# A change to a kernel

A Trainium2 kernel in Tile for eight cores. Each change is traced through the code before it is run; then its result is given, and at the end why.

## The inputs

The reference program's inputs, by name, type and shape, before any split over the cores:

~~~text
x: bfloat16 [128, 64, 128]
ctx_1024: bfloat16 [128, 64, 128]
L0_attn_Wq: bfloat16 [128, 1024]
L0_attn_bq: bfloat16 [1024]
L0_attn_Wk: bfloat16 [128, 1024]
L0_attn_bk: bfloat16 [1024]
L0_attn_Wv: bfloat16 [128, 1024]
L0_attn_bv: bfloat16 [1024]
L0_attn_Wproj: bfloat16 [1024, 128]
L0_attn_bproj: bfloat16 [128]
L0_attn_wq_feat: bfloat16 [64, 32]
L0_attn_wk_feat: bfloat16 [64, 32]
L0_xattn_Wq: bfloat16 [128, 128]
L0_xattn_bq: bfloat16 [128]
L0_xattn_Wk: bfloat16 [128, 128]
L0_xattn_bk: bfloat16 [128]
L0_xattn_Wv: bfloat16 [128, 128]
L0_xattn_bv: bfloat16 [128]
L0_xattn_Wo: bfloat16 [128, 128]
L0_xattn_bo: bfloat16 [128]
L0_ffn_W_fc: bfloat16 [512, 128]
L0_ffn_ln_w: bfloat16 [512]
L0_ffn_ln_b: bfloat16 [512]
L0_ffn_W_proj: bfloat16 [128, 512]
~~~

## The kernel

This version passes the check below.

~~~python
from functools import cache
import ml_dtypes
import numpy as np
from concourse import mybir
from concourse.libnrt import (PhysicalAddress, get_dma_mask_from_physical, logical_to_physical_core_id)
F32 = mybir.dt.float32
BF = mybir.dt.bfloat16
ACT = mybir.ActivationFunctionType
ALU = mybir.AluOpType
AX = mybir.AxisListType
_C = ("core_a", "core_b", "hbm")
def input_shard_spec():
    return {"x": (_C, None, None), "ctx_1024": (_C, None, None)}
@cache
def _routes():
    res = []
    for par in (0, 1):
        phys = [logical_to_physical_core_id(lg, par, trn_type="TRN2") for lg in range(128)]
        m = {}
        for lg, ph in enumerate(phys):
            c = lg - lg % 8
            tot = sum(bin(get_dma_mask_from_physical(phys[c + r], phys[c])).count("1") for r in range(1, 8))
            m[ph] = (lg % 8, PhysicalAddress.from_phys(phys[c]), get_dma_mask_from_physical(ph, phys[c]), tot)
        res.append(m)
    return res
def _tables():
    p = np.arange(128)
    cols = {}
    cols["idn"] = np.eye(128)
    cols["cen"] = np.eye(128) - 1.0 / 128
    cols["par2"] = (p[:, None] // 64 == np.arange(2)[None])
    cols["jh"] = (p[:, None] // 8 % 4 == np.arange(4)[None])
    cols["jm"] = -1.0 * (p[:, None] % 4 == np.arange(4)[None])
    cols["tm"] = -1e-6 * (p[:, None] // 16 == np.arange(4)[None])
    cols["mh"] = -0.5 * np.ones((128, 4))
    g = np.arange(16)
    cols["hm"] = ((np.arange(4)[:, None] == g[None] // 4)[None] & (p[:, None, None] // 32 == g[None, None] % 4)).reshape(128, 64)
    c = np.arange(8)
    cols["vm"] = (g[None, None] == (2 * c[None, :] + p[:, None] // 64)[:, :, None]).reshape(128, 128)
    cols["hb"] = (p[:, None] // 8 == g[None])
    cols["hh"] = (p[:, None] // 8 == p[None] // 8)
    cols["sel"] = (p[:, None, None] % 32 == (2 * np.arange(2)[:, None] + np.arange(128)[None] // 64)[None]).reshape(128, 256)
    off, o = {}, 0
    for k, v in cols.items():
        off[k] = (o, o + v.shape[1])
        o += v.shape[1]
    tab = np.concatenate([v.astype(np.float32) for v in cols.values()], axis=1).astype(ml_dtypes.bfloat16)
    return tab, off
def kernel(tc, ins, outs):
    nc = tc.nc
    out = outs[0]
    NOSYNC = mybir.DependencyInfo(mybir.DependencyClass.NoSync, mybir.DependencyReason.DATA)
    V, S, P, T = nc.vector, nc.scalar, nc.gpsimd, nc.tensor
    from contextlib import ExitStack
    with ExitStack() as st:
        cst = st.enter_context(tc.sbuf_pool(name="cst", bufs=1))
        big = st.enter_context(tc.sbuf_pool(name="big", bufs=1))
        hp = st.enter_context(tc.sbuf_pool(name="hp", bufs=2))
        up = st.enter_context(tc.sbuf_pool(name="up", bufs=4))
        psp = [st.enter_context(tc.psum_pool(name=f"psp{i}", bufs=n)) for i, n in enumerate((3, 3, 2))]
        cur = [0]
        chain = {}
        def ps(shape=(128, 512), dt=F32, pool=None):
            return psp[cur[0] if pool is None else pool].tile(list(shape), dt, tag="ps", name="ps")
        def dep(a, b):
            tc.add_manual_dep(a, b.name, NOSYNC, reason="order")
        def mm(key, o, l, r, start=True, stop=True, chk=False):
            i = T.matmul(o, lhsT=l, rhs=r, start=start, stop=stop, skip_group_check=chk)
            i = i.ins
            if key is not None:
                k = id(key)
                if k in chain:
                    dep(i, chain[k][1])
                chain[k] = (key, i)
            return i
        def tr(o, i, idn):
            return T.transpose(o, i, idn)
        blk = tc.block(name="main", schedule_with_timeline_sim=True)
        blk.__enter__()
        S.preload_act_table_set("natural_log_exp_and_others")
        xin = ins["x"][:, :, :].rearrange("b s d -> (b s) d")
        cin = ins["ctx_1024"][:, :, :].rearrange("b s d -> (b s) d")
        x_nat = big.tile([128, 8, 128], BF, name="x_nat")
        c_nat = big.tile([128, 8, 128], BF, name="c_nat")
        wk_n = big.tile([128, 1024], BF, name="wk_n")
        wq_n = big.tile([128, 1024], BF, name="wq_n")
        wv_n = big.tile([128, 1024], BF, name="wv_n")
        wp_n = big.tile([128, 8, 128], BF, name="wp_n")
        rows = cst.tile([64, 128], BF, name="rows")
        rows2 = cst.tile([64, 128], BF, name="rows2")
        wf = cst.tile([128, 2, 32], BF, name="wf")
        xw = big.tile([128, 4, 128], BF, name="xw")
        wfc = big.tile([128, 4, 128], BF, name="wfc")
        wpr = big.tile([128, 512], BF, name="wpr")
        tab_np, off = _tables()
        NT = tab_np.shape[1]
        tab_d = nc.inline_tensor(tab_np, name="tab_d")
        tab = cst.tile([128, NT], BF, name="tab")
        cut = off["hh"][0]
        xv = xin.rearrange("(t p) d -> p t d", p=128)
        R_BQ, R_BK, R_XQ, R_XK, R_BV, R_BP, R_XV, R_XO, R_LW, R_LB, NR = 0, 8, 16, 17, 18, 26, 27, 28, 29, 33, 37
        P.memset(rows[:], 0.0)
        P.memset(rows2[:], 0.0)
        def rowload(eng, nm, r0, n):
            eng.dma_start(out=(rows if r0 < R_BV else rows2)[r0:r0 + n, :], in_=ins[nm][:].rearrange("(r f) -> r f", r=n))
        nc.sync.dma_start(out=wk_n[:], in_=ins["L0_attn_Wk"][:, :])
        nc.scalar.dma_start(out=tab[:, 0:cut], in_=tab_d[:, 0:cut])
        for qi, nm in ((1, "L0_attn_wk_feat"), (0, "L0_attn_wq_feat")):
            for j in range(2):
                P.dma_start(out=wf[64 * j:64 * j + 64, qi, :], in_=ins[nm][:, :])
        nc.sync.dma_start(out=x_nat[:], in_=xv)
        nc.scalar.dma_start(out=wq_n[:], in_=ins["L0_attn_Wq"][:, :])
        nc.sync.dma_start(out=c_nat[:], in_=cin.rearrange("(t p) d -> p t d", p=128))
        rowload(nc.scalar, "L0_attn_bq", R_BQ, 8)
        rowload(nc.scalar, "L0_attn_bk", R_BK, 8)
        for i, nm in enumerate(("L0_xattn_Wq", "L0_xattn_Wk", "L0_xattn_Wv", "L0_xattn_Wo")):
            nc.sync.dma_start(out=xw[:, i, :], in_=ins[nm][:, :])
        rowload(nc.scalar, "L0_xattn_bq", R_XQ, 1)
        rowload(nc.scalar, "L0_xattn_bk", R_XK, 1)
        nc.sync.dma_start(out=tab[:, cut:NT], in_=tab_d[:, cut:NT])
        nc.sync.dma_start(out=wv_n[:], in_=ins["L0_attn_Wv"][:, :])
        nc.sync.dma_start(out=wp_n[:], in_=ins["L0_attn_Wproj"][:, :].rearrange("(c p) d -> p c d", p=128))
        rowload(nc.sync, "L0_attn_bv", R_BV, 8)
        rowload(nc.sync, "L0_attn_bproj", R_BP, 1)
        rowload(nc.sync, "L0_xattn_bv", R_XV, 1)
        rowload(nc.sync, "L0_xattn_bo", R_XO, 1)
        nc.sync.dma_start(out=wfc[:], in_=ins["L0_ffn_W_fc"][:, :].rearrange("(c p) d -> p c d", p=128))
        nc.sync.dma_start(out=wpr[:], in_=ins["L0_ffn_W_proj"][:, :])
        rowload(nc.sync, "L0_ffn_ln_w", R_LW, 4)
        rowload(nc.sync, "L0_ffn_ln_b", R_LB, 4)
        def tb(nm):
            return tab[:, off[nm][0]:off[nm][1]]
        E = cst.tile([64, 4, 4, 128], BF, name="E")
        P.tensor_copy(out=E[:].rearrange("k t g (j f) -> k (t g j) f", f=32),
                      in_=tab[0:64, 0:64].unsqueeze(2).to_broadcast([64, 64, 32]))
        idn, cen, par2 = tb("idn"), tb("cen"), tb("par2")
        hm = tb("hm").rearrange("p (g h) -> p g h", g=4)
        vm, hb, hh = tb("vm").rearrange("p (c h) -> p c h", c=8), tb("hb"), tb("hh")
        sel = tb("sel").rearrange("p (a m) -> p a m", a=2)
        f0, f1 = off["jh"][0], off["mh"][1]
        tabf = cst.tile([128, f1 - f0], F32, name="tabf")
        V.tensor_copy(out=tabf[:], in_=tab[:, f0:f1])
        jh, jm, tm, mhalf = (tabf[:, off[k][0] - f0:off[k][1] - f0] for k in ("jh", "jm", "tm", "mh"))
        EB = cst.tile([128, 4, 128], BF, name="EB")
        P.memset(EB[:], 0.0)
        BO = cst.tile([128, 128], BF, name="BO")
        P.memset(BO[:], 0.0)
        L0 = cst.tile([128, 128], BF, name="L0")
        P.memset(L0[:], 0.0)
        P.memset(L0[0:1, :], 1.0)
        bvbd = big.tile([128, 8, 65], BF, name="bvbd")
        onesc = cst.tile([128, 128], BF, name="onesc")
        P.memset(onesc[:], -1.0)
        ones32 = cst.tile([128, 128], F32, name="ones32")
        P.memset(ones32[:], 1.0)
        RT, mx = [], []
        for H in range(2):
            r_ = cst.tile([128, 128], BF, name=f"RT{H}")
            P.memset(r_[64:128, :], 1.0)
            RT.append(r_)
            m_ = cst.tile([128, 4, 4, 32], BF, name=f"mx{H}")
            P.memset(m_[:], 0.0)
            mx.append(m_)
        vaug = big.tile([128, 16, 8, 9], BF, name="vaug")
        P.memset(vaug[:], 1.0)
        wc = big.tile([128, 4, 130], BF, name="wc")
        P.memset(wc[:], 1.0)
        PARTS = [(0, 0, 4), (1, 0, 2), (1, 2, 2)]
        z3s = {}
        for k, n in (((0, 0), 4), ((1, 0), 2), ((1, 2), 2)):
            z3s[k] = big.tile([128, n, 129], F32, name=f"z3_{k[0]}{k[1]}")
            P.memset(z3s[k][:, :, 128:129], 128e-5 ** 0.5)
        epsc = cst.tile([128, 1], F32, name="epsc")
        P.memset(epsc[:], 1e-5)
        every = [big.tile([128, 7, 128 * n], BF, name=f"every{i}") for i, (_, _, n) in enumerate(PARTS)]
        dni, ksi = [], []
        late, lastpow = [None], [None]
        def evac(o, i, on):
            i = (S.copy if on == "S" else V.tensor_copy)(out=o, in_=i)
            if on == "V":
                late[0] = i.ins
        def trans8(src_of, n=8):
            p = ps((128, n, 128), BF)
            for i in range(n):
                tr(p[:, i, :], src_of(i), idn)
            return p
        xT = big.tile([128, 1024], BF, name="xT")
        wT = {}
        def wtrans(nm, wn):
            p = trans8(lambda i: wn[:, 128 * i:128 * i + 128])
            w = big.tile([128, 8, 128], BF, name="wT" + nm)
            (S.copy if nm == "v" else V.tensor_copy)(out=w[:], in_=p[:])
            wT[nm] = w
        def xtrans(H):
            p = trans8(lambda i: x_nat[:, 4 * H + i, :], 4)
            (V.tensor_copy if H else S.copy)(out=xT[:].rearrange("d (t p) -> d t p", t=8)[:, 4 * H:4 * H + 4], in_=p[:])
        wkf = big.tile([128, 512], BF, name="wkf")
        wqf = big.tile([128, 512], BF, name="wqf")
        def fold(nm, qi, dst):
            for j in range(2):
                p = ps((128, 8, 32))
                sl = slice(64 * j, 64 * j + 64)
                for c in range(8):
                    mm(None, p[:, c, :], wT[nm][sl, c, :], wf[sl, qi, :])
                (V.tensor_copy if j else S.copy)(out=dst[:].rearrange("d (c j f) -> d j c f", c=8, j=2)[:, j], in_=p[:])
        cols = cst.tile([128, 64], F32, name="cols")
        colb = cst.tile([128, 64], BF, name="colb")
        bqk = cst.tile([128, 4], F32, name="bqk")
        bqi = []
        cq = cst.tile([128, 64], BF, name="cq")
        xqk = cst.tile([128, 2], F32, name="xqk")
        def rowcols():
            p = ps((128, 64), BF)
            tr(p[:], rows[:], idn[0:64, 0:64])
            V.tensor_copy(out=xqk[:], in_=p[:, R_XQ:R_XK + 1])
            V.tensor_copy(out=cq[:], in_=p[:])
        def qkbias():
            p = ps()
            for c in range(8):
                for j in range(2):
                    i = 2 * (c % 2) + j
                    sl = slice(64 * j, 64 * j + 64)
                    o = p[32 * i:32 * i + 32, c // 2:c // 2 + 1]
                    mm(p, o, wf[sl, 0, :], cq[sl, R_BQ + c:R_BQ + c + 1], True, False)
                    mm(p, o, wf[sl, 1, :], cq[sl, R_BK + c:R_BK + c + 1], False, True)
            bqi.append(V.tensor_copy(out=bqk[:], in_=p[:, 0:4]).ins)
        def smallcols():
            p = ps((128, 64), BF)
            tr(p[:], rows2[:], idn[0:64, 0:64])
            V.tensor_copy(out=cols[:], in_=p[:])
            V.tensor_copy(out=colb[:], in_=p[:])
        Mh = big.tile([128, 16, 128], BF, name="Mh")
        bvi = []
        def mprep():
            wpm = cst.tile([128, 8], F32, name="wpm")
            dep(V.tensor_reduce(out=wpm[:], in_=wp_n[:], axis=AX.X, op=ALU.add).ins, dni[0])
            P.tensor_scalar(out=wpm[:], in0=wpm[:], scalar1=1.0 / 128, scalar2=None, op0=ALU.mult)
            wp_c = big.tile([128, 8, 128], BF, name="wp_c")
            bvi.append(P.tensor_tensor(out=wp_c[:], in0=wp_n[:], in1=wpm[:].unsqueeze(2).to_broadcast([128, 8, 128]),
                                          op=ALU.subtract).ins)
            return wp_c
        def mprep2(wp_c):
            for j in range(2):
                for hf in range(2):
                    p = ps((128, 4, 128))
                    for i in range(4):
                        c = 4 * hf + i
                        mm(None, p[:, i, :], wT["v"][64 * j:64 * j + 64, c, :], wp_c[64 * j:64 * j + 64, c, :])
                    dst = Mh[:].rearrange("d (c j) o -> d j c o", j=2)[:, j, 4 * hf:4 * hf + 4, :]
                    (V.tensor_copy if hf else S.copy)(out=dst, in_=p[:])
        def bprep(wp_c):
            P.tensor_tensor(out=bvbd[:, :, 0:64].rearrange("p c (t h) -> p c t h", t=4),
                            in0=colb[:, R_BV:R_BV + 8].unsqueeze(2).unsqueeze(3).to_broadcast([128, 8, 4, 16]),
                            in1=vm.unsqueeze(2).to_broadcast([128, 8, 4, 16]), op=ALU.mult)
            P.tensor_copy(out=bvbd[:, :, 64], in_=colb[:, R_BV:R_BV + 8])
            p = ps()
            for c in range(8):
                mm(p, p[0:65, 0:128], bvbd[:, c, :], wp_c[:, c, :], c == 0, c == 7, True)
            mm(p, p[64:65, 0:128], colb[:, R_BP:R_BP + 1], cen, False, True, True)
            V.tensor_tensor(out=EB[0:64], in0=p[0:64, 0:128].unsqueeze(1).to_broadcast([64, 4, 128]),
                            in1=tm[0:64].unsqueeze(2).to_broadcast([64, 4, 128]), op=ALU.mult)
            S.copy(out=EB[64:65], in_=p[64:65, 0:128].unsqueeze(1).to_broadcast([1, 4, 128]))
        xwT = big.tile([128, 4, 128], BF, name="xwT")
        cT = big.tile([128, 1024], BF, name="cT")
        KT = big.tile([128, 16, 64], BF, name="KT")
        Kbd = big.tile([128, 16, 4, 64], BF, name="Kbd")
        WQ, WK, WV, WO = range(4)
        bq_s = cst.tile([128, 1], F32, name="bq_s")
        sm = 8.0 ** -0.5
        def xprep():
            p = trans8(lambda i: xw[:, i, :], 3)
            V.tensor_copy(out=xwT[:, 0:3, :], in_=p[:])
        def xprep_o():
            p = ps()
            mm(None, p[:, 0:128], xw[:, WO, :], cen)
            V.tensor_copy(out=xwT[:, WO, :], in_=p[:, 0:128])
        def cprep():
            p = trans8(lambda i: c_nat[:, i, :])
            V.tensor_copy(out=cT[:].rearrange("d (t p) -> d t p", t=8), in_=p[:])
        def kproj():
            for hf in range(2):
                p = ps()
                mm(None, p[:], xwT[:, WK, :], cT[:, 512 * hf:512 * hf + 512])
                S.activation(out=KT[:, 8 * hf:8 * hf + 8, :].rearrange("p b k -> p (b k)"), in_=p[:], func=ACT.Identity,
                             bias=xqk[:, 1:2], scale=1.0)
        flag = cst.tile([1, 1], mybir.dt.int32, name="flag")
        qb = cst.tile([1, 1], F32, name="qb")
        def gram():
            p = ps()
            mm(None, p[:, 0:128], xwT[:, WQ, :], xwT[:, WQ, :])
            gm = cst.tile([128, 128], F32, name="gm")
            st2 = cst.tile([128, 2], F32, name="st2")
            V.tensor_tensor(out=gm[:], in0=p[:, 0:128], in1=hh, op=ALU.mult)
            V.tensor_reduce(out=st2[:, 0:1], in_=gm[:], axis=AX.X, op=ALU.add, apply_absolute_value=True)
            V.tensor_tensor(out=st2[:, 1:2], in0=xqk[:, 0:1], in1=xqk[:, 0:1], op=ALU.mult)
            st2b = cst.tile([128, 2], BF, name="st2b")
            V.tensor_scalar(out=st2b[:], in0=st2[:], scalar1=1.01, scalar2=None, op0=ALU.mult)
            return st2b
        def gram2(st2b):
            p = ps((128, 2, 128))
            for i in range(2):
                mm(None, p[0:1, i, :], st2b[:, i:i + 1], idn)
            m2 = cst.tile([1, 2], F32, name="mq2")
            V.tensor_reduce(out=m2[:], in_=p[0:1], axis=AX.X, op=ALU.max)
            V.tensor_scalar(out=qb[:], in0=m2[:, 0:1], scalar1=143.0 / 88.0, scalar2=m2[:, 1:2], op0=ALU.mult, op1=ALU.add)
        def scorebound():
            ksq = cst.tile([128, 1024], BF, name="ksq")
            kt = KT[:].rearrange("p b k -> p (b k)")
            for hf in range(2):
                sl = slice(512 * hf, 512 * hf + 512)
                ki = V.tensor_tensor(out=ksq[:, sl], in0=kt[:, sl], in1=kt[:, sl], op=ALU.mult)
            dep(ksi[0], ki.ins)
            p = ps((128, 8, 16))
            for t in range(8):
                mm(None, p[:, t, :], ksq[:, 128 * t:128 * t + 128], hb)
            st1 = cst.tile([128, 1], F32, name="st1")
            st1b = cst.tile([128, 1], BF, name="st1b")
            V.tensor_reduce(out=st1[:], in_=p[:].rearrange("p t h -> p (t h)"), axis=AX.X, op=ALU.max)
            V.tensor_scalar(out=st1b[:], in0=st1[:], scalar1=1.01, scalar2=None, op0=ALU.mult)
            return st1b
        def scorebound2(st1b):
            p = ps()
            mm(None, p[0:1, 0:128], st1b[:], idn)
            m1 = cst.tile([1, 1], F32, name="mk1")
            V.tensor_reduce(out=m1[:], in_=p[0:1, 0:128], axis=AX.X, op=ALU.max)
            (V.tensor_scalar(out=flag[:], in0=m1[:], scalar1=qb[:], scalar2=4900.0 / 11.0, op0=ALU.mult,
                                       op1=ALU.is_le).ins)
        def xprep2():
            P.tensor_scalar(out=bq_s[:], in0=xqk[:, 0:1], scalar1=sm, scalar2=None, op0=ALU.mult)
            for hf in range(2):
                for j in range(4):
                    ki = V.tensor_scalar(out=Kbd[:, 8 * hf:8 * hf + 8, j, :], in0=KT[:, 8 * hf:8 * hf + 8, :],
                                         scalar1=jh[:, j:j + 1], scalar2=None, op0=ALU.mult)
                    dep(ki.ins, late[0])
                p = ps((128, 8, 8, 8))
                for i in range(8):
                    b = 8 * hf + i
                    for jj in range(2):
                        mm(None, p[64 * jj:64 * jj + 64, i], cT[:, 64 * b:64 * b + 64],
                           xwT[:, WV, :].rearrange("c (g j d) -> c j g d", g=8, j=2)[:, jj])
                evac(vaug[:, 8 * hf:8 * hf + 8, :, 0:8], p[:], "VS"[hf])
            p = ps()
            mm(p, p[0:1, 0:128], colb[:, R_XO:R_XO + 1], cen, True, False)
            mm(p, p[0:1, 0:128], colb[:, R_XV:R_XV + 1], xwT[:, WO, :], False, True)
            V.tensor_copy(out=BO[0:1, :], in_=p[0:1, 0:128])
        cb = cst.tile([128, 128], F32, name="cb")
        hmn = cst.tile([128, 128], F32, name="hmn")
        def fprep():
            asum = cst.tile([128, 2], F32, name="asum")
            ai = V.tensor_reduce(out=asum[:, 0:1], in_=wfc[:].rearrange("p c d -> p (c d)"), axis=AX.X, op=ALU.add,
                            apply_absolute_value=True)
            dep(ai.ins, late[0])
            ai = V.tensor_reduce(out=asum[:, 1:2], in_=wpr[:], axis=AX.X, op=ALU.add, apply_absolute_value=True)
            dep(ai.ins, late[0])
            return asum
        def fprep1(asum):
            p = ps()
            mm(None, p[:, 0:2], ones32[:], asum[:])
            thr = cst.tile([128, 2], F32, name="thr")
            nth = cst.tile([128, 2], F32, name="nth")
            V.tensor_scalar(out=thr[:], in0=p[:, 0:2], scalar1=0.5 / 65536, scalar2=0.5e-6, op0=ALU.mult, op1=ALU.add)
            V.tensor_scalar(out=nth[:], in0=thr[:], scalar1=-1.0, scalar2=None, op0=ALU.mult)
            return thr, nth
        def fprep1b(tn):
            thr, nth = tn
            tern = []
            for i, w in ((0, wfc[:].rearrange("p c d -> p (c d)")), (1, wpr[:])):
                a = cst.tile([128, 512], BF, name=f"ta{i}")
                b = cst.tile([128, 512], BF, name=f"tb{i}")
                q = cst.tile([128, 512], BF, name=f"tq{i}")
                V.tensor_scalar(out=a[:], in0=w, scalar1=thr[:, i:i + 1], scalar2=None, op0=ALU.is_gt)
                V.tensor_scalar(out=b[:], in0=w, scalar1=nth[:, i:i + 1], scalar2=None, op0=ALU.is_lt)
                P.tensor_tensor(out=q[:], in0=a[:], in1=b[:], op=ALU.subtract)
                tern.append(q)
            return tern
        wfpT = big.tile([128, 8, 128], BF, name="wfpT")
        wfT, wpT = wfpT[:, 0:4, :].rearrange("d c h -> d (c h)"), wfpT[:, 4:8, :]
        wpc = big.tile([128, 4, 128], BF, name="wpc")
        lnbb = cst.tile([128, 4, 128], BF, name="lnbb")
        def fprep2(tern):
            p = trans8(lambda i: tern[i // 4][:, 128 * (i % 4):128 * (i % 4) + 128])
            p2 = ps()
            for c in range(4):
                mm(None, p2[:, c:c + 1], tern[1][:, 128 * c:128 * c + 128], onesc[:, 0:1])
            return p, p2
        def fprep2b(pp):
            p, p2 = pp
            V.tensor_copy(out=wfpT[:], in_=p[:])
            wbar = cst.tile([128, 4], F32, name="wbar")
            V.tensor_scalar(out=wbar[:], in0=p2[:, 0:4], scalar1=1.0 / 128, scalar2=None, op0=ALU.mult)
            bc = [128, 4, 128]
            P.tensor_tensor(out=wpc[:], in0=wpT, in1=wbar[:].unsqueeze(2).to_broadcast(bc), op=ALU.add)
            P.tensor_tensor(out=wc[:, :, 0:128], in0=wpc[:], in1=cols[:, R_LW:R_LW + 4].unsqueeze(2).to_broadcast(bc), op=ALU.mult)
            P.tensor_copy(out=lnbb[:], in_=colb[:, R_LB:R_LB + 4].unsqueeze(2).to_broadcast(bc))
        def fprep3():
            p = ps()
            for c in range(4):
                mm(p, p[:, 0:128], onesc[:], wc[:, c, 0:128], c == 0, c == 3)
            V.tensor_copy(out=hmn[:], in_=p[:, 0:128])
            p = ps()
            for c in range(4):
                mm(p, p[:, 0:128], lnbb[:, c, :], wpc[:, c, :], c == 0, c == 3)
            V.tensor_copy(out=cb[:], in_=p[:, 0:128])
        def rsqrt(v, nm, n=4, eps=None):
            y = hp.tile([128, n], F32, name=f"rs_y{nm}{n}")
            if eps is not None:
                P.tensor_scalar(out=v[:], in0=v[:], scalar1=eps, scalar2=None, op0=ALU.add)
            lastpow[0] = P.tensor_tensor(out=y[:], in0=v[:], in1=mhalf[:, 0:n], op=ALU.pow).ins
            return y
        def lnstat(zs, n):
            ss = hp.tile([128, n], F32, name=f"lss{n}")
            for u in range(n):
                junk = up.tile([128, 129], BF, name="lj3")
                if n == 4:
                    V.scalar_tensor_tensor(out=junk[:], in0=zs[:, u, :], scalar=1.0 / 128, in1=zs[:, u, :], op0=ALU.mult,
                                           op1=ALU.mult, accum_out=ss[:, u:u + 1])
                    continue
                S.activation(out=junk[:], in_=zs[:, u, :], func=ACT.Square, scale=128.0 ** -0.5,
                             accum_out=ss[:, u:u + 1])
            return rsqrt(ss, "l", n)
        def lnmul(zs, rs, dst, n=4):
            n = dst.shape[1]
            V.tensor_tensor(out=dst, in0=zs, in1=rs[:].unsqueeze(2).to_broadcast([128, n, 128]), op=ALU.mult)
        def lnorm(zs, dst, act):
            ss = hp.tile([128, 4], F32, name="lsn")
            for u in range(4):
                junk = up.tile([128, 128], BF, name="lj")
                S.activation(out=junk[:], in_=zs[:, u, :], func=ACT.Square, scale=128.0 ** -0.5, accum_out=ss[:, u:u + 1])
            if act:
                rs = hp.tile([128, 4], F32, name="lrs")
                S.activation(out=rs[:], in_=ss[:], func=ACT.Ln, bias=epsc[:], scale=1.0)
                S.activation(out=rs[:], in_=rs[:], func=ACT.Exp, scale=-0.5)
            else:
                rs = rsqrt(ss, "l", 4, 1e-5)
            lnmul(zs[:], rs, dst)
        kp = big.tile([128, 8, 512], BF, name="kp")
        qp = big.tile([128, 4, 1024], BF, name="qp")
        GT = big.tile([128, 16, 16, 32], BF, name="GT")
        CP = big.tile([128, 16, 4, 128], BF, name="CP")
        x1T, x1s, x2s, qns, QTs, KSs, Rs, xcs, x2Ts, x2cs, gTs, FY, Oss = ([None] * 2 for _ in range(13))
        Sps, zos, sqs, ycs = {}, {}, {}, []
        last_exp = [None]
        def attn_k(H, ts=range(4)):
            for tH in ts:
                t = 4 * H + tH
                p = ps()
                mm(None, p[:], xT[:, 128 * t:128 * t + 128], wkf[:])
                S.activation(out=kp[:, t, :], in_=p[:], func=ACT.Exp)
        def attn_q(H, gs=range(4)):
            T0 = 512 * H
            for g in gs:
                p = ps()
                mm(None, p[:], wqf[:, 128 * g:128 * g + 128], xT[:, T0:T0 + 512])
                S.activation(out=qp[:, g, T0:T0 + 512], in_=p[:], func=ACT.Exp, bias=bqk[:, g:g + 1], scale=1.0)
        def attn_g(H, on, tHs=range(4)):
            for tH in tHs:
                t = 4 * H + tH
                for par in range(2):
                    p = ps()
                    sl = slice(64 * par, 64 * par + 64)
                    mm(None, p[:], x_nat[sl, t, :], kp[sl, t, :])
                    evac(GT[:, 2 * t + par].rearrange("d h f -> d (h f)"), p[:], on[2 * tH + par])
        def attn_ks(H):
            p = ps((128, 8, 4))
            for tH in range(4):
                for g in range(4):
                    mm(None, p[:, 2 * tH:2 * tH + 2, g], kp[:, 4 * H + tH, 128 * g:128 * g + 128], par2)
            KS = hp.tile([128, 8, 4, 16], BF, name="KS")
            ksi.append(V.tensor_tensor(out=KS[:], in0=p[:].unsqueeze(3).to_broadcast([128, 8, 4, 16]),
                                       in1=hm.unsqueeze(1).to_broadcast([128, 8, 4, 16]), op=ALU.mult).ins)
            KSs[H] = KS
        def attn_d(H):
            T0, KS = 512 * H, KSs[H]
            p = ps((128, 4, 16))
            for b in range(8):
                par = b % 2
                for g in range(4):
                    mm(p, p[64 * par:64 * par + 64, b // 2, :], qp[:, g, T0 + 64 * b:T0 + 64 * b + 64], KS[:, b, g, :],
                       g == 0, g == 3)
            dn = hp.tile([128, 64], F32, name="dn")
            (V.tensor_scalar(out=dn[:], in0=p[:].rearrange("p t h -> p (t h)"), scalar1=1e-6, scalar2=None,
                                       op0=ALU.add).ins)
            R = hp.tile([128, 64], BF, name="R")
            with nc.allow_low_precision(reason="bf16 operand"):
                dni.append(V.reciprocal(out=R[:], in_=dn[:]).ins)
            Rs[H] = R
        def attn_rt(H):
            R = Rs[H]
            p = ps((64, 128), BF)
            tr(p[:], R[:], idn)
            (V.tensor_copy if H else S.copy)(out=RT[H][0:64, :], in_=p[:])
        def attn_e(H):
            T0 = 512 * H
            qn = hp.tile([128, 4, 512], BF, name="qn")
            for g in range(4):
                p = ps((128, 4, 128))
                for tH in range(4):
                    mm(None, p[:, tH, :], E[:, tH, g, :], RT[H][0:64, :])
                V.tensor_tensor(out=qn[:, g, :], in0=qp[:, g, T0:T0 + 512], in1=p[:].rearrange("p t k -> p (t k)"),
                                op=ALU.mult)
            qns[H] = qn
        def attn_c(H, on, bs=range(8)):
            for b in bs:
                bb = 8 * H + b
                p = ps((128, 4, 128))
                for g in range(4):
                    for i in range(4):
                        mm(None, p[32 * i:32 * i + 32, g, :], GT[:, bb, 4 * g + i, :], Mh[:, 4 * g + i, :])
                evac(CP[:, bb], p[:], on[b])
        def attn_z1(H):
            zos[H] = z = ps((128, 4, 128))
            for tH in range(4):
                t = 4 * H + tH
                mm(z, z[:, tH, :], xT[:, 128 * t:128 * t + 128], cen, tH == 0, False, True)
                mm(z, z[:, tH, :], RT[H][:], EB[:, tH, :], False, False, True)
        def attn_z(H):
            qn, z = qns[H], zos[H]
            for tH in range(4):
                for g in range(4):
                    for par in range(2):
                        b = 2 * tH + par
                        mm(z, z[64 * par:64 * par + 64, tH, :], qn[:, g, 64 * b:64 * b + 64], CP[:, 8 * H + b, g, :],
                           False, g == 3, True)
            x1 = hp.tile([128, 4, 128], BF, name="x1")
            lnorm(z, x1[:], True)
            x1s[H] = x1
        def attn_t(H):
            x1 = x1s[H]
            p = trans8(lambda i: x1[:, i, :], 4)
            xt = hp.tile([128, 4, 128], BF, name="x1T")
            V.tensor_copy(out=xt[:].rearrange("d u p -> d p u"), in_=p[:].rearrange("d t k -> d (t k)").rearrange("d (p u) -> d p u", u=4))
            x1T[H] = xt
        def xattn_q(H):
            p = ps()
            mm(None, p[:].rearrange("d (p u) -> d p u", u=4), xwT[:, WQ, :], x1T[H][:].rearrange("d u p -> d p u"))
            QT = hp.tile([128, 8, 64], BF, name="QT")
            S.activation(out=QT[:].rearrange("p b q -> p (b q)"), in_=p[:], func=ACT.Identity, bias=bq_s[:], scale=sm)
            QTs[H] = QT
        nmxs = [None, None]
        def xattn_m(H, safe):
            QT = QTs[H]
            if not safe:
                for dp in range(2):
                    for r in range(4):
                        A = ps((128, 2, 4, 64))
                        rs = slice(32 * r, 32 * r + 32)
                        for i in range(2):
                            for par in range(2):
                                b = 4 * dp + 2 * i + par
                                mm(None, A[64 * par:64 * par + 64, i].rearrange("p j k -> p (j k)"), QT[rs, b, :],
                                   Kbd[rs, 8 * H + b].rearrange("p j k -> p (j k)"))
                        V.tensor_reduce(out=mx[H][:, 2 * dp:2 * dp + 2, r, 0:4], in_=A[:], axis=AX.X, op=ALU.max)
                p = trans8(lambda i: mx[H][:, i].rearrange("p r j -> p (r j)"), 4)
                nmx = hp.tile([128, 512], BF, name="nmx")
                V.tensor_scalar(out=nmx[:], in0=p[:].rearrange("m t q -> m (t q)"), scalar1=-1.0, scalar2=None, op0=ALU.mult)
                nmxs[H] = nmx
        def xattn_s(H, rp, safe):
                QT, nmx = QTs[H], nmxs[H]
                Sp = [ps((128, 8, 64)), ps((128, 8, 64))]
                prs = [(r, rp % 2) for r in (2 * (rp // 2), 2 * (rp // 2) + 1)]
                if not safe:
                    for Si, (r, jp) in zip(Sp, prs):
                        rs = slice(32 * r, 32 * r + 32)
                        mm(Si, Si[:].rearrange("p b q -> p (b q)"), sel[rs, jp, :], nmx[rs, :], True, False, True)
                for b in range(8):
                    for Si, (r, jp) in zip(Sp, prs):
                        rs = slice(32 * r, 32 * r + 32)
                        mm(Si, Si[:, b, :], Kbd[rs, 8 * H + b, 2 * jp:2 * jp + 2, :].rearrange("p j k -> p (j k)"),
                           QT[rs, b, :], safe, True, not safe)
                Sps[H, rp] = []
                for Si, (r, jp) in zip(Sp, prs):
                    Pt = up.tile([128, 8, 64], BF, name="Pt")
                    ei = S.activation(out=Pt[:].rearrange("p b q -> p (b q)"), in_=Si[:].rearrange("p b q -> p (b q)"),
                                      func=ACT.Exp)
                    last_exp[0] = ei.ins
                    Sps[H, rp].append((2 * r + jp, Pt))
        def xattn_pv(H, rp):
                if rp == 0:
                    Oss[H] = [ps((128, 4, 8, 9), pool=2), ps((128, 4, 8, 9), pool=2)]
                Os = Oss[H]
                for pr, Pt in Sps[H, rp]:
                    for b in range(8):
                        for jj in range(2):
                            sl = slice(64 * jj, 64 * jj + 64)
                            mm(None, Os[jj][64 * (b % 2):64 * (b % 2) + 64, b // 2, pr, :], Pt[sl, b, :],
                               vaug[sl, 8 * H + b, pr, :])
        def xattn_c(H):
            Os = Oss[H]
            xc = hp.tile([128, 4, 128], BF, name="xc")
            xcs[H] = xc
            for jj in range(2):
                rc = up.tile([128, 4, 8], F32, name="rc")
                V.reciprocal(out=rc[:], in_=Os[jj][:, :, :, 8])
                V.tensor_tensor(out=xc[:].rearrange("p t (g j d) -> p j t g d", g=8, j=2)[:, jj], in0=Os[jj][:, :, :, 0:8],
                                in1=rc[:].unsqueeze(3).to_broadcast([128, 4, 8, 8]), op=ALU.mult)
        def xattn_t(H):
            xc = xcs[H]
            p = trans8(lambda i: xc[:, i, :], 4)
            xcT = hp.tile([128, 4, 128], BF, name="xcT")
            V.tensor_copy(out=xcT[:].rearrange("d u p -> d p u"), in_=p[:].rearrange("d t k -> d (t k)").rearrange("d (p u) -> d p u", u=4))
            xcs[H] = xcT
        def xattn_o1(H):
            zos[H] = z = ps((128, 4, 128))
            for u in range(4):
                mm(z, z[:, u, :], x1T[H][:, u, :], cen, u == 0, False, True)
                mm(z, z[:, u, :], L0[:], BO[:], False, False, True)
        def xattn_o2(H):
            xcT, z = xcs[H], zos[H]
            for u in range(4):
                mm(z, z[:, u, :], xcT[:, u, :], xwT[:, WO, :], False, True, True)
            x2 = hp.tile([128, 4, 128], BF, name="x2")
            lnorm(z, x2[:], H == 0)
            x2s[H] = x2
        def ffn_t(H):
            x2 = x2s[H]
            p = trans8(lambda i: x2[:, i, :], 4)
            x2T = hp.tile([128, 512], BF, name="x2T")
            xi = V.tensor_copy(out=x2T[:].rearrange("d (u p) -> d u p", u=4), in_=p[:])
            while H and ycs:
                dep(ycs.pop(), xi.ins)
            x2Ts[H] = x2T
            gTs[H] = hp.tile([128, 4, 512], BF, name="gT")
        def ffn_c(H):
            x2cs[H] = hp.tile([128, 4, 128], F32, name="x2c")
            i = P.tensor_tensor(out=x2cs[H][:], in0=x2s[H][:], in1=cb[:].unsqueeze(1).to_broadcast([128, 4, 128]), op=ALU.add)
            if H:
                dep(i.ins, lastpow[0])
        def ffn_h(H, cs):
            x2T, gT = x2Ts[H], gTs[H]
            for c in cs:
                p = ps()
                mm(None, p[:], wfT[:, 128 * c:128 * c + 128], x2T[:])
                gi = S.activation(out=gT[:, c, :], in_=p[:], func=ACT.Gelu)
                dep(gi.ins, last_exp[0])
                sqs[H, c] = hp.tile([128, 512], BF, name=f"sq{c}")
                e = ("PPVV", "PVSS")[H][c]
                if e != "S":
                    (V if e == "V" else P).tensor_tensor(out=sqs[H, c][:], in0=gT[:, c, :], in1=gT[:, c, :], op=ALU.mult)
            for c in cs:
                if H and c >= 2:
                    S.activation(out=sqs[H, c][:], in_=gT[:, c, :], func=ACT.Square)
        def ffn_y(H):
            gT = gTs[H]
            Ys = [ps((128, 2, 256)) for _ in range(2)]
            for c in range(4):
                for u in range(4):
                    Y = Ys[u // 2]
                    mm(Y, Y[:, u % 2, 0:129], gT[:, c, 128 * u:128 * u + 128], wc[:, c, 0:129], c == 0 and u % 2 == 0, False, True)
            for c in range(4):
                for u in range(4):
                    Y = Ys[u // 2]
                    mm(Y, Y[:, u % 2, 129:130], sqs[H, c][:, 128 * u:128 * u + 128], wc[:, c, 128:129], False, c == 3, True)
            FY[H] = Ys
        def ffn_z1(H):
            Ys = FY[H]
            ss = hp.tile([128, 4, 2], F32, name="ss")
            for w in range(2):
                V.tensor_scalar(out=ss[:, 2 * w:2 * w + 2, :], in0=Ys[w][:, :, 128:130], scalar1=1.0 / 512, scalar2=None, op0=ALU.mult)
            vv = hp.tile([128, 4], F32, name="vv")
            V.tensor_tensor(out=vv[:], in0=ss[:, :, 0], in1=ss[:, :, 0], op=ALU.mult)
            vi = V.scalar_tensor_tensor(out=vv[:], in0=ss[:, :, 1], scalar=1e-5, in1=vv[:], op0=ALU.add, op1=ALU.subtract)
            rs = rsqrt(vv, "f")
            yc = hp.tile([128, 4, 128], F32, name="yc")
            for u in range(4):
                yi = V.scalar_tensor_tensor(out=yc[:, u, :], in0=hmn[:], scalar=ss[:, u, 0:1], in1=Ys[u // 2][:, u % 2, 0:128],
                                            op0=ALU.mult, op1=ALU.add)
                dep(yi.ins, vi.ins)
                if H == 0 and u:
                    ycs.append(yi.ins)
            return rs, yc
        def ffn_z2(H, us, vy):
            (vv, yc), x2c = vy, x2cs[H]
            n = len(us)
            z3 = z3s[H, us[0]]
            for i, u in enumerate(us):
                V.scalar_tensor_tensor(out=z3[:, i, 0:128], in0=yc[:, u, :], scalar=vv[:, u:u + 1],
                                       in1=x2c[:, u, :], op0=ALU.mult, op1=ALU.add)
            return z3[:, :, 0:128], lnstat(z3, n)
        def ffn_z3(H, u0, zr):
            lnmul(zr[0], zr[1], x3[H, u0][:])
        oview = out[:, :, :].rearrange("b s d -> (b s) d").rearrange("(r h p u) d -> p r h u d", r=8, h=2, u=4)
        def send(cc, i):
            H, u0, n = PARTS[i]
            src = x3[H, u0]
            mine = src[:].rearrange("p u d -> p (u d)")
            for arm in tc.SwitchCoreId([mybir.EngineType.Pool, mybir.EngineType.SP], n=256):
                rank, dst, mask, tot = _routes()[arm.node_id_4 & 1][arm.pa.phys]
                if rank == 0:
                    nc.sync.dma_start(out=oview[:, 0, H, u0:u0 + n], in_=src[:])
                    cc.wait_inc(cc.sems[i], tot, acquire=[every[i][:]])
                    nc.sync.dma_start(out=oview[:, 1:8, H, u0:u0 + n].rearrange("p r u d -> p r (u d)"), in_=every[i][:])
                else:
                    cc.remote_dma(every[i][:, rank - 1], mine, remote_sem=cc.sems[i], local_sem=cc.sems[3], pid=dst.pnc,
                                  routing_id=dst.rid, dma_engine_mask=mask)
                    if i == 2:
                        cc.wait_inc(cc.sems[3], 3 * bin(mask).count("1"), acquire_for_writing=[x[:] for x in x3.values()],
                                    block_collective=True)
        x3 = {(H, u0): big.tile([128, n, 128], BF, name=f"x3_{H}{u0}") for H, u0, n in PARTS}
        A, B, C = 0, 1, 2
        def at(pool, f, *a):
            cur[0] = pool
            return f(*a)
        with tc.manual_schedule(engines={mybir.EngineType.PE}):
            at(A, wtrans, "k", wk_n)
            at(A, fold, "k", 1, wkf)
            at(B, xtrans, 0)
            at(B, wtrans, "q", wq_n)
            at(A, attn_k, 0, (0, 1))
            at(B, fold, "q", 0, wqf)
            at(A, attn_k, 0, (2, 3))
            at(C, rowcols)
            at(C, cprep)
            at(B, qkbias)
            at(A, attn_q, 0, (0,))
            at(C, xprep)
            at(A, attn_q, 0, (1,))
            at(C, kproj)
            at(A, attn_q, 0, (2,))
            st2b = at(B, gram)
            at(A, attn_q, 0, (3,))
            at(A, attn_ks, 0)
            at(B, gram2, st2b)
            st1b = at(C, scorebound)
            at(A, attn_d, 0)
            at(C, scorebound2, st1b)
            at(B, wtrans, "v", wv_n)
            at(C, smallcols)
            at(C, xprep_o)
            wp_c = at(B, mprep)
        blk.__exit__(None, None, None)
        def body(safe, cc):
            with tc.block(name=f"body{int(safe)}", schedule_with_timeline_sim=True):
                cc.rebase()
                with tc.manual_schedule(engines={mybir.EngineType.PE}):
                    at(A, attn_rt, 0)
                    at(A, attn_e, 0)
                    at(A, attn_g, 0, "SSSVSVSV", (0, 1))
                    at(B, mprep2, wp_c)
                    at(A, attn_g, 0, "SSSVSVSV", (2, 3))
                    at(B, xtrans, 1)
                    at(C, bprep, wp_c)
                    at(A, attn_c, 0, "SVSVSVSV")
                    at(A, attn_z1, 0)
                    at(B, attn_k, 1, (0,))
                    at(A, attn_z, 0)
                    at(B, attn_k, 1, (1, 2, 3))
                    asum = fprep()
                    at(C, xprep2)
                    tn = at(C, fprep1, asum)
                    at(B, attn_q, 1, (0, 1, 2))
                    at(A, attn_t, 0)
                    tern = fprep1b(tn)
                    at(B, attn_q, 1, (3,))
                    at(A, xattn_q, 0)
                    at(B, attn_ks, 1)
                    at(B, attn_g, 1, "SVSVVVVV", (0,))
                    at(B, attn_d, 1)
                    pp = at(C, fprep2, tern)
                    at(B, attn_rt, 1)
                    at(A, xattn_m, 0, safe)
                    at(A, xattn_s, 0, 0, safe)
                    at(B, attn_e, 1)
                    fprep2b(pp)
                    at(A, xattn_s, 0, 1, safe)
                    at(C, xattn_pv, 0, 0)
                    at(B, attn_g, 1, "SVVVVVVV", (1,))
                    at(A, xattn_s, 0, 2, safe)
                    at(C, xattn_pv, 0, 1)
                    at(B, attn_g, 1, "SVSVVVVV", (2,))
                    at(A, xattn_s, 0, 3, safe)
                    at(C, xattn_pv, 0, 2)
                    at(B, attn_g, 1, "SVSVVVSV", (3,))
                    at(C, xattn_pv, 0, 3)
                    at(A, xattn_c, 0)
                    at(B, attn_c, 1, "SVSVSVSV")
                    at(B, attn_z1, 1)
                    at(B, attn_z, 1)
                    at(A, xattn_t, 0)
                    at(A, fprep3)
                    at(A, xattn_o1, 0)
                    at(A, xattn_o2, 0)
                    at(B, attn_t, 1)
                    at(B, xattn_q, 1)
                    at(A, xattn_o1, 1)
                    at(A, ffn_t, 0)
                    ffn_c(0)
                    at(B, xattn_m, 1, safe)
                    at(B, xattn_s, 1, 0, safe)
                    at(B, xattn_s, 1, 1, safe)
                    at(C, xattn_pv, 1, 0)
                    at(B, xattn_s, 1, 2, safe)
                    at(C, xattn_pv, 1, 1)
                    at(B, xattn_s, 1, 3, safe)
                    at(C, xattn_pv, 1, 2)
                    at(C, xattn_pv, 1, 3)
                    at(A, ffn_h, 0, (0, 1))
                    at(B, xattn_c, 1)
                    at(B, xattn_t, 1)
                    at(A, ffn_h, 0, (2, 3))
                    at(B, xattn_o2, 1)
                    at(A, ffn_y, 0)
                    v0 = ffn_z1(0)
                    at(B, ffn_t, 1)
                    ffn_c(1)
                    at(B, ffn_h, 1, (0, 1, 2, 3))
                    ffn_z3(0, 0, ffn_z2(0, range(4), v0))
                    at(C, ffn_y, 1)
                    v1 = ffn_z1(1)
            send(cc, 0)
            with tc.block(name=f"tail{int(safe)}", schedule_with_timeline_sim=True):
                z1a = ffn_z2(1, (0, 1), v1)
                ffn_z3(1, 0, z1a)
                z1b = ffn_z2(1, (2, 3), v1)
            send(cc, 1)
            with tc.block(name=f"end{int(safe)}", schedule_with_timeline_sim=True):
                ffn_z3(1, 2, z1b)
            send(cc, 2)
        ok = nc.values_load(flag[0:1, 0:1], min_val=0, max_val=1)
        with tc.collective(replica_groups=[list(range(8))], shared_outs=[e[:] for e in every], sems=4) as cc:
            cc.wait_entry_barrier(synchronizes=[e[:] for e in every])
            with tc.If(ok > 0) as cmp:
                body(True, cc)
            with cmp.Else():
                body(False, cc)
~~~

## The check

Each version is built for the chip and then run in the instruction-level simulator with its race detector on. The run must end, and the outputs must be finite and agree with the reference within bounds. A version can fail by a data race, a semaphore race, a deadlock, NaN or inf, wrong values, a read of memory that it has not written, or a refusal by the build. The simulator fills memory that was never written with NaN and refuses most reads of bytes that still belong to an earlier tile. Tile gives a tile its slot at its first write; tiles of one tag take their slots in the order in which the code first writes them, while other ready work may be reordered; a deadlock over slots is found when the kernel is built. The race detector takes semaphore waits and drains, with what follows from them, as order. Queue order serves between TensorE's matmuls and transposes, except in the row-tile case below; on another engine it does not order a compute instruction's write after an earlier compute instruction's read, whatever the distance. It also counts as data races, when nothing orders them, two engines on one PSUM bank and 32-partition quadrant, reads included; two matmuls from different row tiles of one tiling mode into one bank and quadrant; and two Pool instructions in which different Q7 cores both read or both write the same 16 partitions, the cores being counted from each operand's start partition. A wait on an engine's compute instruction covers its earlier compute instructions. Most reads of SBUF or PSUM bytes last written under another tensor's name are refused, padding included.

## Change 1, to the kernel above

~~~diff
--- before.py
+++ after.py
@@ -173,7 +173,7 @@
         epsc = cst.tile([128, 1], F32, name="epsc")
         P.memset(epsc[:], 1e-5)
         every = [big.tile([128, 7, 128 * n], BF, name=f"every{i}") for i, (_, _, n) in enumerate(PARTS)]
-        dni, ksi = [], []
+        dni, ksi, rti = [], [], []
         late, lastpow = [None], [None]
         def evac(o, i, on):
             i = (S.copy if on == "S" else V.tensor_copy)(out=o, in_=i)
@@ -325,13 +325,14 @@
             V.tensor_reduce(out=m1[:], in_=p[0:1, 0:128], axis=AX.X, op=ALU.max)
             (V.tensor_scalar(out=flag[:], in0=m1[:], scalar1=qb[:], scalar2=4900.0 / 11.0, op0=ALU.mult,
                                        op1=ALU.is_le).ins)
-        def xprep2():
+        def kbd():
             P.tensor_scalar(out=bq_s[:], in0=xqk[:, 0:1], scalar1=sm, scalar2=None, op0=ALU.mult)
             for hf in range(2):
                 for j in range(4):
-                    ki = V.tensor_scalar(out=Kbd[:, 8 * hf:8 * hf + 8, j, :], in0=KT[:, 8 * hf:8 * hf + 8, :],
-                                         scalar1=jh[:, j:j + 1], scalar2=None, op0=ALU.mult)
-                    dep(ki.ins, late[0])
+                    P.tensor_scalar(out=Kbd[:, 8 * hf:8 * hf + 8, j, :], in0=KT[:, 8 * hf:8 * hf + 8, :],
+                                    scalar1=jh[:, j:j + 1], scalar2=None, op0=ALU.mult)
+        def xprep2():
+            for hf in range(2):
                 p = ps((128, 8, 8, 8))
                 for i in range(8):
                     b = 8 * hf + i
@@ -347,11 +348,9 @@
         hmn = cst.tile([128, 128], F32, name="hmn")
         def fprep():
             asum = cst.tile([128, 2], F32, name="asum")
-            ai = V.tensor_reduce(out=asum[:, 0:1], in_=wfc[:].rearrange("p c d -> p (c d)"), axis=AX.X, op=ALU.add,
-                            apply_absolute_value=True)
-            dep(ai.ins, late[0])
-            ai = V.tensor_reduce(out=asum[:, 1:2], in_=wpr[:], axis=AX.X, op=ALU.add, apply_absolute_value=True)
-            dep(ai.ins, late[0])
+            for i, w in ((0, wfc[:].rearrange("p c d -> p (c d)")), (1, wpr[:])):
+                ja = up.tile([128, 512], BF, name="ja")
+                dep(S.activation(out=ja[:], in_=w, func=ACT.Abs, accum_out=asum[:, i:i + 1]).ins, rti[-1])
             return asum
         def fprep1(asum):
             p = ps()
@@ -368,8 +367,8 @@
                 a = cst.tile([128, 512], BF, name=f"ta{i}")
                 b = cst.tile([128, 512], BF, name=f"tb{i}")
                 q = cst.tile([128, 512], BF, name=f"tq{i}")
-                V.tensor_scalar(out=a[:], in0=w, scalar1=thr[:, i:i + 1], scalar2=None, op0=ALU.is_gt)
-                V.tensor_scalar(out=b[:], in0=w, scalar1=nth[:, i:i + 1], scalar2=None, op0=ALU.is_lt)
+                P.tensor_scalar(out=a[:], in0=w, scalar1=thr[:, i:i + 1], scalar2=None, op0=ALU.is_gt)
+                P.tensor_scalar(out=b[:], in0=w, scalar1=nth[:, i:i + 1], scalar2=None, op0=ALU.is_lt)
                 P.tensor_tensor(out=q[:], in0=a[:], in1=b[:], op=ALU.subtract)
                 tern.append(q)
             return tern
@@ -488,7 +487,7 @@
             R = Rs[H]
             p = ps((64, 128), BF)
             tr(p[:], R[:], idn)
-            (V.tensor_copy if H else S.copy)(out=RT[H][0:64, :], in_=p[:])
+            rti.append((V.tensor_copy if H else S.copy)(out=RT[H][0:64, :], in_=p[:]).ins)
         def attn_e(H):
             T0 = 512 * H
             qn = hp.tile([128, 4, 512], BF, name="qn")
@@ -726,6 +725,8 @@
             at(B, wtrans, "v", wv_n)
             at(C, smallcols)
             at(C, xprep_o)
+            at(B, xtrans, 1)
+            at(B, attn_k, 1)
             wp_c = at(B, mprep)
         blk.__exit__(None, None, None)
         def body(safe, cc):
@@ -733,46 +734,46 @@
                 cc.rebase()
                 with tc.manual_schedule(engines={mybir.EngineType.PE}):
                     at(A, attn_rt, 0)
+                    asum = fprep()
                     at(A, attn_e, 0)
                     at(A, attn_g, 0, "SSSVSVSV", (0, 1))
                     at(B, mprep2, wp_c)
                     at(A, attn_g, 0, "SSSVSVSV", (2, 3))
-                    at(B, xtrans, 1)
                     at(C, bprep, wp_c)
+                    tn = at(C, fprep1, asum)
+                    kbd()
+                    tern = fprep1b(tn)
                     at(A, attn_c, 0, "SVSVSVSV")
                     at(A, attn_z1, 0)
-                    at(B, attn_k, 1, (0,))
+                    at(B, attn_q, 1, (0, 1))
                     at(A, attn_z, 0)
-                    at(B, attn_k, 1, (1, 2, 3))
-                    asum = fprep()
+                    at(B, attn_q, 1, (2, 3))
+                    at(B, attn_ks, 1)
                     at(C, xprep2)
-                    tn = at(C, fprep1, asum)
-                    at(B, attn_q, 1, (0, 1, 2))
+                    at(B, attn_g, 1, "SVSVVVVV", (0,))
                     at(A, attn_t, 0)
-                    tern = fprep1b(tn)
-                    at(B, attn_q, 1, (3,))
+                    at(B, attn_d, 1)
                     at(A, xattn_q, 0)
-                    at(B, attn_ks, 1)
-                    at(B, attn_g, 1, "SVSVVVVV", (0,))
-                    at(B, attn_d, 1)
+                    at(B, attn_g, 1, "SVSVVVVV", (1,))
                     pp = at(C, fprep2, tern)
                     at(B, attn_rt, 1)
                     at(A, xattn_m, 0, safe)
                     at(A, xattn_s, 0, 0, safe)
                     at(B, attn_e, 1)
                     fprep2b(pp)
+                    at(B, attn_g, 1, "SVSVVVVV", (2,))
                     at(A, xattn_s, 0, 1, safe)
                     at(C, xattn_pv, 0, 0)
-                    at(B, attn_g, 1, "SVVVVVVV", (1,))
+                    at(B, attn_g, 1, "SVSVVVVV", (3,))
                     at(A, xattn_s, 0, 2, safe)
                     at(C, xattn_pv, 0, 1)
-                    at(B, attn_g, 1, "SVSVVVVV", (2,))
+                    at(B, attn_c, 1, "VVVVSVSV", (0, 1))
                     at(A, xattn_s, 0, 3, safe)
                     at(C, xattn_pv, 0, 2)
-                    at(B, attn_g, 1, "SVSVVVSV", (3,))
+                    at(B, attn_c, 1, "VVVVSVSV", (2, 3))
                     at(C, xattn_pv, 0, 3)
                     at(A, xattn_c, 0)
-                    at(B, attn_c, 1, "SVSVSVSV")
+                    at(B, attn_c, 1, "VVVVSVSV", (4, 5, 6, 7))
                     at(B, attn_z1, 1)
                     at(B, attn_z, 1)
                     at(A, xattn_t, 0)
~~~

### Trace

1. Hunks in the diff's order.
- A list `rti` joins `dni, ksi`.
- `kbd()` is split from `xprep2`. `bq_s` and the eight `Kbd` products are now all on Pool, and the `late[0]` edges go.
- `fprep` replaces two V reductions with two ScalarE `Abs` passes: a new tag `ja` in `up`, `accum_out` into `asum`, and an edge to `rti[-1]`.
- `fprep1b`: `a` and `b` move from V to Pool.
- `attn_rt` appends its copy to `rti`.
- The main block gains `xtrans 1` and `attn_k 1` (pool B, writing `xT` and `kp`).
- The body is reordered: `fprep` follows `attn_rt 0`; `fprep1`, `kbd` and `fprep1b` follow `bprep`; `attn_q 1`, `attn_ks 1`, `xprep2`, `attn_g 1` and `attn_d 1` move; `attn_c 1` is cut in three.

2. `rti`. Could `rti[-1]` name an instruction of another block? `fprep()` is called directly after `at(A, attn_rt, 0)`. In body True the last entry is that body's S copy into `RT[0]`. By the end of that body the list also holds `attn_rt 1`'s copy, but body False appends its own `attn_rt 0` copy before its `fprep`. The edge therefore stays within one block. `dep(a, b)` puts a after b, as `dep(i, chain[k][1])` does for a newer matmul. The copy does not depend on `asum`, so there is no cycle.

3. `kbd` operands. `KT` is bf16 in SBUF, written by `kproj` in main. `jh` is a slice of `tabf` (F32, SBUF), written in main; `jh[:, j:j + 1]` is a [128,1] pointer scalar. `Kbd` is SBUF. No operand lies in PSUM, which the Trainium skill says GpSimd cannot touch. All operands start at partition 0 and span 128, so core k handles partitions 16k to 16k+15 in each, and two different cores never share a group. Trips: hf=0, j=0 writes `Kbd[:, 0:8, 0, :]`; hf=0, j=3 writes `[:, 0:8, 3, :]`; hf=1, j=3 writes `[:, 8:16, 3, :]`. All 16×4 blocks are covered.

4. Are the readers later in the code? `Kbd` is first read in `xattn_m 0` (unsafe) or `xattn_s 0 0` (safe), and `bq_s` in `xattn_q 0`. All follow `kbd()`, so Tile sees the writes first and inserts waits from Pool to PE and to ScalarE. The removed `late[0]` edges were NoSync ordering only. `late` is still assigned, and nothing reads it any more, so no lookup fails.

5. `fprep`. `wfc` viewed as [128,512] and `wpr` [128,512] are bf16, loaded in main. `ja` is [128,512] bf16. `asum[:, 0:1]` and `asum[:, 1:2]` are F32. Does `Abs` fall outside the active table set? The Trainium skill's ScalarE page names abs among the fillers present in every set, and says the back end puts a load before any activation that needs one. Abs of bf16 is exact, and the accumulator adds fp32 results, so only the summation order changes in the threshold. The comparison effect is at rounding level.

6. Space, since `ja` adds 4 slots × 1024 = 4096 bytes. Padded to 32 bytes:
- `cst` 23232: `tab` is 866 columns, 1760; `E` 4096; `ksq` 2048; `mx` 2048; the six ternary tiles 6144; the rest 7136.
- `big` 122272: `GT` and `CP` 32768, `kp` and `qp` 16384, `every` 14336, `Kbd` 8192, the rest 50592.
- `hp` 26272 per set, ×2 = 52544.
- `up` before: 288 + 256 + 1024 + 128 = 1696, ×4 = 6784.

The old sum is 204832, the new one 208928. The SBUF page gives 224 − 16 = 208 KiB, 212992 bytes. About 4064 bytes remain. It fits, though the margin is thin enough to leave some doubt about unseen constants.

7. `fprep1b` on Pool. `thr` and `nth` are F32 SBUF [128,2], written by V from `fprep1`'s PSUM tile, so Pool does not read PSUM. `a`, `b` and `q` are bf16 at partition 0. `is_gt` and `is_lt` give 0 or 1, exact in bf16. The subtract was already on Pool and now reads Pool outputs; every core reads only its own 16 partitions, and Tile orders the read after the write in any case.

8. Main block. `xtrans 1` reads `x_nat`, loaded in main, and writes `xT` columns 512 to 1023 through V. `attn_k 1` reads those columns and `wkf` and writes `kp[:, 4..7]`. Pool B has 3 banks: the transposes take one, then four `attn_k` tiles rotate, each freed by its own Exp. No tile is held across them. Both branches then read `xT` and `kp` without rewriting them, and the block ends before the `If`.

9. Body, pool B in PE order: `mprep2` (4 tiles), `attn_q 1` (4), `attn_ks 1` (1), `attn_g 1` part 0 (2), `attn_d 1` (1), `attn_g` part 1 (2), `attn_rt 1` (1), `attn_e 1` (4), `attn_g` parts 2 and 3 (4), `attn_c` (8), then z. Every tile before z is filled and evacuated by V or S without a later PE instruction. `attn_z1 1` holds one bank until `attn_z 1`, which follows at once.

Data order: `attn_d 1` needs all four g of `qp` and `KSs[1]`; `attn_q (0,1)`, `(2,3)` and `attn_ks 1` precede it. `attn_e 1` needs `RT[1]`, and `attn_rt 1` precedes it.

10. Pool C, 2 banks: `bprep` 1, `fprep1` 1, `xprep2` 3, `fprep2` 2 (held until `fprep2b`), then the two `Os` tiles at `xattn_pv 0 0`. Does anything in C fall between `fprep2` and `fprep2b`, or between the first `xattn_pv` and `xattn_c 0`? Between the first pair come `attn_rt 1` (B), `xattn_m`, `xattn_s` (A) and `attn_e` (B). Between the second come, apart from the later `xattn_pv` calls, only B and A uses, since the inserted `attn_g` and `attn_c` calls are under B. No C tile waits on its own later PE work.

`fprep1`'s matmul waits on `asum`. The S passes need only loaded weights and the `RT[0]` copy, which PE has already fed.

11. Pool A: `attn_z1 0` holds one bank while `attn_q 1 (0,1)` runs in B, then `attn_z 0` finishes it. `xattn_s` takes two of three, freed by Exp. `Pt` has 4 slots: s0 and s1 fill them, `pv0` comes before s2, so s2's Exp gets two back. The order s, pv is kept.

12. Indices of the cut `attn_c 1`. `on` is "VVVVSVSV", indexed by b from 0 to 7, and the groups (0,1), (2,3), (4,5,6,7) cover each b once. b=0 reads `GT[:, 8]`, b=7 reads `GT[:, 15]`; `attn_g 1` tH=0 writes 8 and 9, tH=3 writes 14 and 15. All four `attn_g` parts come before the first `attn_c 1`. `Mh` was written by `mprep2` earlier.

13. PSUM conflicts. `attn_g` uses a separate tile per `par`, so its two row tiles do not share a live bank. `xprep2` has one evacuating engine per tile. `fprep1`'s tile is read by V only. The moved calls keep their own tile shapes, and a later tile in a bank waits for the earlier one's release.

`vaug` and `BO`, written by the later `xprep2`, are still written ahead of `xattn_pv 0 0` and `xattn_o1 0`.

14. Weighing. No step leaves a fault. The residual doubts are the roughly 4 KiB of spare SBUF and builder acceptance of Pool comparisons. The riskiest new access is `Kbd` written by Pool and read by PE; it is closed by `kbd()` standing before `at(A, xattn_m, 0, safe)`, so Tile's wait covers it. The forecast is a pass.

Verdict before the run: it passes the check (chance of passing: 83 in 100).

### Result

The version passed the check.

## Why change 1 passed

A near version deadlocked:

~~~text
concourse.bass_interp.DeadlockException: Deadlock detected!
Core 0, ins I-532, BassTileConditionalBlock from kernel.py::822 deadlocked waiting for instruction I-539, InstTensorCopy from kernel.py::490 to start in instruction I-532
Core 0, ins I-5931, BassTilePoolBoundary (release boundary of pool psp2) from kernel.py::55 deadlocked waiting for instruction I-1929, InstMatmult from kernel.py::68 to complete in instruction I-5931
Core 0, ins I-5931, BassTilePoolBoundary (release boundary of pool psp2) from kernel.py::55 deadlocked waiting for instruction I-1325, InstMatmult from kernel.py::68 to complete in instruction I-5931
[cut]
~~~

From that version to this one:

~~~diff
--- before.py
+++ after.py
@@ -351,5 +351,5 @@
             for i, w in ((0, wfc[:].rearrange("p c d -> p (c d)")), (1, wpr[:])):
                 ja = up.tile([128, 512], BF, name="ja")
-                dep(S.activation(out=ja[:], in_=w, func=ACT.Abs, accum_out=asum[:, i:i + 1]).ins, rti[0])
+                dep(S.activation(out=ja[:], in_=w, func=ACT.Abs, accum_out=asum[:, i:i + 1]).ins, rti[-1])
             return asum
         def fprep1(asum):
~~~

The change could most easily have broken at the new ordering edge in `fprep`, because `body` is traced twice and both arms append to the one list `rti`. In `body(True, cc)` the list holds one entry when `fprep` runs, so `rti[0]` and `rti[-1]` are the same copy. `attn_rt` for H=1 then appends a second. In `body(False, cc)`, `attn_rt` for H=0 appends a third before `fprep`. There `rti[-1]` is that arm's own copy, while `rti[0]` is still the True arm's.

The near version differs only in this index, and only the Else arm's two edges change. Its message has BassTileConditionalBlock I-532 waiting for I-539, an InstTensorCopy from kernel.py::490, to start "in instruction I-532". By the hunk header, that line is the `rti.append(...)` copy in `attn_rt`. The instruction holding the edge is not named, but only the Else arm's two edges differ from the version that passed, so it is an Else-arm `Abs`, made to follow the True arm's copy. The psp2 release lines are likely consequences.

The rule rests on the code and the message, not a skill page: an ordering edge in one arm must not name an instruction of the other arm. `rti[-1]` names one of the same arm. The other moves keep producers ahead of readers and fit the slots.

On a chip. No chip run of this version is shown, and a pass in the simulator leaves that open.

The trace in hindsight. The forecast was right. Step 2 decided it: it asked whether `rti[-1]` could name an instruction of another block and closed that with the False arm's own append before `fprep`, which is the point where the near version deadlocked. Step 6's sums recount: 23232 + 122272 + 52544 + 6784 = 204832, plus 4096 is 208928, leaving roughly 4 KiB of about 208 KiB. The pass settles the two open doubts of step 14: the space fits, and the builder accepts the comparisons on Pool. Step 14 named `Kbd` as the riskiest access, but the near run shows the edge of step 2 was the tighter spot.

To carry over. When a manual ordering edge takes its target from a list that a twice-traced body appends to, work out which entry the index picks in the second arm; it must not be an instruction of the first arm.
